# A change to a kernel

A Trainium2 kernel in raw Bass. Each change is traced through the code before it is run; then its result is given, and at the end why.

## The inputs

From the reference program:

~~~python
kernel_name = 'mk_prb_d1_jaxref_r8_bd8a87'
~~~

The reference program's inputs, by name, type and shape:

~~~text
L0_attn_x: float32 [8, 512, 128]
L0_attn_W1q: float32 [128, 128]
L0_attn_b1q: float32 [128]
L0_attn_W2q: float32 [128, 128]
L0_attn_b2q: float32 [128]
L0_attn_W1k: float32 [128, 128]
L0_attn_b1k: float32 [128]
L0_attn_W2k: float32 [128, 128]
L0_attn_b2k: float32 [128]
L0_attn_W1v: float32 [128, 128]
L0_attn_b1v: float32 [128]
L0_attn_W2v: float32 [128, 128]
L0_attn_b2v: float32 [128]
L0_attn_ln_w: float32 [128]
L0_attn_ln_b: float32 [128]
L0_ffn_Ws1: float32 [128, 512]
L0_ffn_bs1: float32 [512]
L0_ffn_Ws2: float32 [256, 128]
L0_ffn_bs2: float32 [128]
L0_ffn_We1: float32 [12, 128, 768]
L0_ffn_be1: float32 [12, 768]
L0_ffn_We2: float32 [12, 384, 128]
L0_ffn_be2: float32 [12, 128]
L0_ffn_Wr: float32 [128, 12]
L0_ffn_br: float32 [12]
~~~

## The kernel

This version passes the check below. Parts that the changes do not touch are left out, as marked.

~~~python
import concourse.bass as bass
from concourse import mybir
from contextlib import ExitStack
P = 128
BATCH, SEQ, D = 8, 512, 128
TOKENS = BATCH * SEQ
TPB = SEQ // P
TILES = TOKENS // P
E, TOP = 12, 2
HS, HR = 2 * D, 3 * D
CS, CR = HS // P, HR // P
SLOTS = 256
SUB = SLOTS // P
EXPERT_TILES = (TOP * TOKENS + E * (SLOTS - 1)) // SLOTS
ALL_SLOTS = EXPERT_TILES * SLOTS
SUBTILES = ALL_SLOTS // P
EPS = 1e-5
INV_SCALE = 1.0 / float(128 * 256) ** 0.5
INV_TAU = 1.0 / 1.5
MASKED = -3.0e38
ASSIGN = TOP * TILES
ET = E * TILES
PAIRS = BATCH // 2
E_PAIRS = EXPERT_TILES // 2
CHUNK = 8
INV_RING = 4
INV_STEPS = ASSIGN // CHUNK
RING = 2
WEIGHT_RING = 4
E_TURNS = (EXPERT_TILES - 2) // WEIGHT_RING
C_ID = 0
C_MASK = C_ID + P
C_BEFORE = C_MASK + SEQ
C_REV = C_BEFORE + P
C_TILE = C_REV + ET
C_IOTA = C_TILE + EXPERT_TILES * E
C_TOKEN = C_IOTA + P
C_ALL = C_TOKEN + ASSIGN
# ... lines 39 to 41 left out
B_ALL = B_S1 + 2 * CS
R_BR = 0
R_B2V = R_BR + E
R_LNW = R_B2V + D
R_LNB = R_LNW + D
R_BS2 = R_LNB + D
R_ALL = R_BS2 + D
W1_ALL = 2 * HR + 2 * CR
W2_ALL = CR * D + D
def block_kernel(nc, x, w1, w2, ws1, ws2, expert1, expert2, wr, consts, bias_cols, bias_rows, out):
    fp32, fp32r, fp16 = mybir.dt.float32, mybir.dt.float32r, mybir.dt.float16
    i32, u32 = mybir.dt.int32, mybir.dt.uint32
    ALU, ACT, AX = mybir.AluOpType, mybir.ActivationFunctionType, mybir.AxisListType
# ... lines 55 to 57 left out
    xn_rows = nc.dram_tensor("xn_rows", [TOKENS, D], fp32, kind="Internal").ap()
    slot_y = nc.dram_tensor("slot_y", [ALL_SLOTS, D], fp32, kind="Internal").ap()
# ... lines 60 to 64 left out
    with ctx:
        def sb(name, shape, dt=fp32):
            return ctx.enter_context(nc.sbuf_tensor(name, shape, dt))
        def sem(name):
            return ctx.enter_context(nc.semaphore(name))
        def sems(*names):
            return [sem(n) for n in names]
        x_all = sb("x_all", [P, TILES, D])
        xT_hi, xT_lo = sb("xT_hi", [P, TOKENS], fp32r), sb("xT_lo", [P, TOKENS], fp32r)
# ... lines 74 to 84 left out
        wr_sb = sb("wr_sb", [P, E])
        cst = sb("cst", [P, C_ALL])
        bcol = sb("bcol", [P, B_ALL])
# ... lines 88 to 93 left out
        before16, ones16, zeros16, iota16 = (sb(n, [P, P], fp16) for n in ("before16", "ones16", "zeros16", "iota16"))
        qbias = sb("qbias", [P, 1])
        lnb_bs2 = sb("lnb_bs2", [P, D])
        half_neg = sb("half_neg", [P, TILES])
        table_in = sb("table_in", [P, 1])
        x_stats = sb("x_stats", [P, TILES, 6])
        x_mean, x_rstd, x_shift = (sb(n, [P, TILES]) for n in ("x_mean", "x_rstd", "x_shift"))
        var_eps, diff = sb("var_eps", [P, TILES]), sb("diff", [P, TILES])
        xn_all = acc
        xnT_st = sb("xnT_st", [P, 2, SEQ])
        scratch = sb("scratch", [P, 9 * ET])
        lg, lg2, hit, total, cum, pos, ones_et = (scratch[:, n * ET:(n + 1) * ET] for n in range(7))
        picked = hit
        best = sb("best", [P, TOP, TILES])
        first = sb("first", [P, TILES])
        choice = scratch[:, 7 * ET:9 * ET].rearrange("p (k n) -> p k n", k=TOP)
        taken = sb("taken", [P, ET], fp16)
        cnt_f, tiles_f, tile_end, run_off = (sb(n, [P, E]) for n in ("cnt_f", "tiles_f", "tile_end", "run_off"))
        cnt_i, tiles_i = sb("cnt_i", [P, E], i32), sb("tiles_i", [P, E], i32)
        slot_f = sb("slot_f", [P, TOP, TILES])
        slot = sb("slot", [P, TOP, TILES], u32)
        ended = scratch[:, 2 * W1_ALL:2 * W1_ALL + EXPERT_TILES * E]
        owner_f = sb("owner_f", [P, EXPERT_TILES])
        owner = sb("owner", [P, EXPERT_TILES], i32)
        gap, ratio, denom = (sb(n, [P, TILES]) for n in ("gap", "ratio", "denom"))
        weight = sb("weight", [P, TOP, TILES])
        h_sb = sb("h_sb", [P, 2, SEQ])
        kT_st = h_sb
        gate_sb = sb("gate_sb", [P, 2, SEQ])
        sT = sb("sT", [P, 2, TPB, SEQ])
        act_sb = sT[:, 1, :, :].rearrange("p (u c) s -> p u c s", u=2)
        eact = sT[:, 0, 0:CR, :].rearrange("p c (u s) -> p u c s", u=2)
        slot_i, high_i, low_i = (sb(n, [P, ASSIGN], i32) for n in ("slot_i", "high_i", "low_i"))
        high, low16 = sb("high", [P, ASSIGN]), sb("low16", [P, ASSIGN], fp16)
        high_st, token_st = sb("high_st", [P, INV_RING, CHUNK]), sb("token_st", [P, INV_RING, CHUNK])
        low_hot = sT[:, 0, :, :].rearrange("p t s -> p (t s)").bitcast(fp16).rearrange(
            "p (n r) -> p n r", r=P)[:, 0:INV_RING * CHUNK, :].rearrange("p (u c) r -> p u c r", u=INV_RING)
        high_token = sT[:, 1, :, :].rearrange("p t s -> p (t s)").bitcast(fp16)[:, 0:INV_RING * CHUNK * SUBTILES].rearrange(
            "p (u c a) -> p u c a", u=INV_RING, a=SUBTILES)
        slot_token = sb("slot_token", [P, SUBTILES], u32)
        spare = sT[:, 1, :, :].rearrange("p t s -> p (t s)")
        e1_sb = [scratch[:, 0:W1_ALL], scratch[:, W1_ALL:2 * W1_ALL], spare[:, 2 * W2_ALL:2 * W2_ALL + W1_ALL],
                 cst[:, C_BEFORE:C_BEFORE + W1_ALL]]
        e1_hi, e1_lo = sb("e1_hi", [P, 2, 2 * HR], fp32r), sb("e1_lo", [P, 2, 2 * HR], fp32r)
        eb1 = sb("eb1", [P, 2, 2 * CR])
        e2_sb = [xnT_st[:, 0, :], xnT_st[:, 1, :], spare[:, 0:W2_ALL], spare[:, W2_ALL:2 * W2_ALL]]
        idx_st = sb("idx_st", [P, 2, SUB], u32)
        xs_sb = sb("xs_sb", [P, 2, SUB, D])
        xsT_hi, xsT_lo = sb("xsT_hi", [P, 2, SLOTS], fp32r), sb("xsT_lo", [P, 2, SLOTS], fp32r)
        egate = gate_sb[:, :, 0:SLOTS]
        ys_sb = h_sb[:, 1, :].rearrange("p (u s d) -> p u s d", u=2, d=D)
        o_stats = sb("o_stats", [P, 2 * TPB, 6])
        o_mean, o_rstd, o_shift, o_var_eps, o_diff = (sb(n, [P, 2 * TPB]) for n in ("o_mean", "o_rstd", "o_shift", "o_var_eps", "o_diff"))
        y_st = scratch[:, 0:2 * TOP * SEQ].rearrange("p (u k t d) -> p u k t d", u=2, k=TOP, d=D)
        bank = [ctx.enter_context(nc.psum_tensor(f"bank{i}", [P, 512], fp32)) for i in range(8)]
        const_in, bias_in, w1_in, w_in = sems("const_in", "bias_in", "w1_in", "w_in")
        x_in = [sem(f"x_in{q}") for q in range(4)]
        set_up, cast, w_high, w_low = sems("set_up", "cast", "w_high", "w_low")
        a_stat, a_step, a_var, a_rstd, a_shift = sems("a_stat", "a_step", "a_var", "a_rstd", "a_shift")
        a_xn, a_xn_act, a_tr, a_st, a_hi, a_lo, a_lg = sems("a_xn", "a_xn_act", "a_tr", "a_st", "a_hi", "a_lo", "a_lg")
        kept = sem("kept")
        b_h, b_gelu, b_o, b_evac = sems("b_h", "b_gelu", "b_o", "b_evac")
        r_step, r_taken, r_rank, r_slot, r_split, r_owner, r_gap, r_exp = sems(
            "r_step", "r_taken", "r_rank", "r_slot", "r_split", "r_owner", "r_gap", "r_exp")
        i_st, i_high, i_mm, i_done, i_map = sems("i_st", "i_high", "i_mm", "i_done", "i_map")
        e_x, e_st = (sems(f"{n}0", f"{n}1") for n in ("e_x", "e_st"))
# ... lines 160 to 167 left out
        f_weight, f_scaled, f_w, f_y0, f_y1, f_res, stored = sems(
            "f_weight", "f_scaled", "f_w", "f_y0", "f_y1", "f_res", "stored")
        B_ITEMS, D_ITEMS = 3 * BATCH, CS * BATCH
        def expert_tile(i, n):
            return WEIGHT_RING * i + n, n % WEIGHT_RING, i + n // WEIGHT_RING, WEIGHT_RING // 2 * i + n // 2
        SCORE_BANKS = (2, 3, 6, 7)
        SIDE_PAIRS = TILES // 2
        QT = TILES // 4
        HALF = TILES // 2
        block = ctx.enter_context(nc.Block())
        @block.sync
        def _(sp):
            for s in e_st:
                sp.sem_inc(s, 16)
            for q in range(4):
                sp.dma_start(x_all[:, q * QT:(q + 1) * QT, :], x_tiled[:, q * QT:(q + 1) * QT, :]).then_inc(x_in[q], 16)
            sp.dma_start(cst[:, :], consts).then_inc(const_in, 16)
            sp.dma_start(wr_sb[:, :], wr).then_inc(bias_in, 16)
            sp.dma_start(brow[:, :], bias_rows).then_inc(bias_in, 16)
            sp.dma_start(bcol[:, :], bias_cols).then_inc(bias_in, 16)
            for n in range(3):
                sp.dma_start(w1_sb[:, n * D:(n + 1) * D], w1[n]).then_inc(w1_in, 16)
# ... lines 190 to 197 left out
            def owner_rows(j):
                return ds(sp.value_load(owner[0:1, ds(j, 1)], min_val=0, max_val=E - 1) * P, P)
            def load_first(t):
                j, k, _, _ = t
                rows = owner_rows(j)
                if not (isinstance(j, int) and j < WEIGHT_RING):
                    sp.wait_ge(e_wlo, CR * (j - 1))
                    sp.sem_inc(wait_holder, 1)
                sp.dma_start(e1_sb[k], expert1_rows[rows, :]).then_inc(e_w1[k], 16)
            def load_second(t):
                j, k, _, _ = t
                rows = owner_rows(j)
                if not (isinstance(j, int) and j < WEIGHT_RING):
                    sp.wait_ge(e_yev, j - 1)
                    sp.sem_inc(wait_holder, 1)
                sp.dma_start(e2_sb[k], expert2_rows[rows, :]).then_inc(e_w2[k], 16)
            def store(t):
                j, k, _, _ = t
                sp.wait_ge(e_yev, j + 1 + RING)
                sp.dma_start(slot_y_tiled[:, ds(j * SUB, SUB), :], ys_sb[:, k % 2, :, :]).then_inc(e_st[k % 2], 16)
            sp.wait_ge(r_owner, 1)
            sp.wait_ge(r_slot, 1)
            for n in range(2):
                load_first(expert_tile(0, n))
            sp.wait_ge(a_lo, BATCH)
            sp.wait_ge(a_lg, BATCH)
            for n in range(2):
                load_second(expert_tile(0, n))
            sp.wait_ge(i_map, 1)
            for n in range(2, WEIGHT_RING):
                load_first(expert_tile(0, n))
                load_second(expert_tile(0, n))
            TURNS = (EXPERT_TILES - WEIGHT_RING) // WEIGHT_RING
            with sp.Fori(0, TURNS) as i:
                for n in range(WEIGHT_RING):
                    load_first(expert_tile(i, n + WEIGHT_RING))
                    store(expert_tile(i, n))
                    load_second(expert_tile(i, n + WEIGHT_RING))
            for n in range(WEIGHT_RING * TURNS, EXPERT_TILES):
# ... lines 237 to 240 left out
            def store_sums(b):
                sp.dma_start(out_tiled[:, ds(b * TPB, TPB), :], acc[:, ds(b * TPB, TPB), :]).then_inc(stored, 16)
            with sp.Fori(0, BATCH - 1) as b:
                sp.wait_ge(f_res, b + 1)
                store_sums(b)
            sp.wait_ge(f_y1, BATCH)
            store_sums(BATCH - 1)
            sp.wait_ge(stored, 16 * BATCH)
        @block.gpsimd
        def _(pool):
            nc.gpsimd.memset(half_neg[:, :], -0.5).then_inc(set_up, 1)
            nc.gpsimd.memset(ones16[:, :], 1.0).then_inc(set_up, 1)
            nc.gpsimd.memset(zeros16[:, :], 0.0).then_inc(set_up, 1)
            nc.gpsimd.memset(ones_et[:, :], 1.0).then_inc(set_up, 1)
            pool.wait_ge(set_up, 4)
            def a_root(q):
                at = slice(q * QT, (q + 1) * QT)
                pool.wait_ge(a_var, q + 1)
                nc.gpsimd.tensor_tensor(x_rstd[:, at], var_eps[:, at], half_neg[:, at], ALU.pow).then_inc(a_rstd, 1)
            def a_low(b):
                pool.wait_ge(a_hi, b + 1)
                at = slice(b * SEQ, (b + 1) * SEQ)
                nc.gpsimd.tensor_tensor(xT_lo[:, at], xnT_st[:, b % 2, :], xT_hi[:, at].bitcast(fp32), ALU.subtract).then_inc(a_lo, 1)
            a_root(0)
            a_root(1)
            a_low(0)
            a_root(2)
            a_low(1)
            a_low(2)
            a_root(3)
            for b in range(3, BATCH):
                a_low(b)
            pool.wait_ge(w_high, 1)
            nc.gpsimd.tensor_tensor(w1_lo[:, :], w1_sb[:, :], w1_hi[:, :].bitcast(fp32), ALU.subtract).then_inc(w_low, 1)
            pool.wait_ge(w_high, 3)
            nc.gpsimd.tensor_tensor(ws1_lo[:, :], ws1_sb[:, :], ws1_hi[:, :].bitcast(fp32), ALU.subtract).then_inc(w_low, 1)
            def gather_rows(j, u):
                pool.wait_ge(e_tr, j + 1)
                nc.gpsimd.tensor_copy(idx_st[:, u, :], slot_token[:, ds(j * SUB, SUB)]).then_inc(e_idx, 1)
                pool.wait_ge(e_idx, j + 1)
                pool.sem_inc(wait_holder, 1)
                for s in range(SUB):
                    nc.gpsimd.indirect_dma_start(xs_sb[:, u, s, :], None, xn_rows,
                                                 bass.IndirectOffsetOnAxis(ap=idx_st[:, u, s:s + 1], axis=0)).then_inc(e_x[u], 16)
            def prepare(i):
                at = ds(2 * i, 2)
                nc.gpsimd.tensor_tensor(acc[:, at, :], x_all[:, at, :], lnb_bs2[:, :].unsqueeze(1).to_broadcast([P, 2, D]),
                                        ALU.add).then_inc(e_side, 1)
                nc.gpsimd.tensor_tensor(v_all[:, at, :], v_all[:, at, :],
                                        brow[:, R_B2V:R_B2V + D].unsqueeze(1).to_broadcast([P, 2, D]), ALU.add).then_inc(e_side, 1)
            pool.wait_ge(i_map, 1)
            pool.wait_ge(kept, 16 * 4)
# ... lines 293 to 303 left out
            for b in range(BATCH):
                if b >= 2:
                    pool.wait_ge(f_y1, b - 1)
                for k in range(TOP):
                    for t in range(TPB):
# ... lines 309 to 311 left out
                        if b % 2 == 1 and (k, t) == (0, 2):
                            pool.wait_ge(c_var, b // 2 + 1)
                            nc.gpsimd.tensor_tensor(o_rstd[:, :], o_var_eps[:, :], half_neg[:, 0:2 * TPB], ALU.pow).then_inc(c_rstd, 1)
        @block.scalar
        def _(act):
            for s in (b_gelu, b_evac, e_xhi, e_gate, c_on, d_gate):
                act.sem_inc(s, RING)
            def a_normal(b):
                t = b * TPB + TPB - 1
                act.wait_ge(a_shift, t // QT + 1)
                nc.scalar.activation(xn_all[:, t, :], x_all[:, t, :], ACT.Identity, bias=x_shift[:, t:t + 1],
                                     scale=x_rstd[:, t:t + 1]).then_inc(a_xn_act, 1)
            def a_out(b):
                act.wait_ge(a_tr, b + 1)
                if b >= 2:
                    act.wait_ge(a_lg, b - 1)
                    act.wait_ge(a_lo, b - 1)
                nc.scalar.activation(xnT_st[:, b % 2, :], bank[4 + b % 2][:, :], ACT.Copy).then_inc(a_st, 1)
                nc.scalar.activation(xT_hi[:, b * SEQ:(b + 1) * SEQ], bank[4 + b % 2][:, :], ACT.Copy).then_inc(a_hi, 1)
            a_normal(0)
            a_normal(1)
            for b in range(BATCH - 2):
                a_normal(b + 2)
                a_out(b)
            act.wait_ge(w1_in, 16 * 3)
            nc.scalar.activation(w1_hi[:, :], w1_sb[:, :], ACT.Copy).then_inc(w_high, 1)
            for b in range(BATCH - 2, BATCH):
                a_out(b)
            act.wait_ge(bias_in, 48)
            nc.scalar.mul(qbias[:, :], bcol[:, B_2:B_2 + 1], INV_SCALE).then_inc(w_high, 1)
            act.wait_ge(w_in, 16 * 5)
            nc.scalar.activation(ws1_hi[:, :], ws1_sb[:, :], ACT.Copy).then_inc(w_high, 1)
            act.wait_ge(w_high, 3)
            def gelu(m, n, h):
                act.wait_ge(b_h, m + 1)
                act.wait_ge(b_o, m + 1)
                nc.scalar.activation(h_sb[:, h, :], bank[h][:, :], ACT.Gelu, bias=bcol[:, B_1 + n:B_1 + n + 1]).then_inc(b_gelu, 1)
            def evac(m, b, n, h):
                act.wait_ge(b_o, m + 1 + RING)
                if n == 0:
                    nc.scalar.activation(qT_all[:, ds(b * SEQ, SEQ)], bank[2 + h][:, :], ACT.Identity,
                                         bias=qbias[:, :], scale=INV_SCALE).then_inc(b_evac, 1)
                elif n == 1:
                    nc.scalar.activation(kT_all[:, ds(b * SEQ, SEQ)], bank[2 + h][:, :], ACT.Identity,
                                         bias=bcol[:, B_2 + 1:B_2 + 2]).then_inc(b_evac, 1)
                else:
                    nc.scalar.activation(v_all[:, ds(b * TPB, TPB), :],
                                         bank[2 + h][:, :].rearrange("p (t d) -> p t d", d=D), ACT.Copy).then_inc(b_evac, 1)
            def qkv_pair(i):
                for k in range(6):
                    gelu(6 * i + k, k % 3, k % 2)
                    if k:
                        evac(6 * i + k - 1, 2 * i + (k - 1) // 3, (k - 1) % 3, (k - 1) % 2)
                evac(6 * i + 5, 2 * i + 1, 2, 1)
# ... lines 366 to 368 left out
            def weight_high(t, c):
                j, k, use, _ = t
                if c == 0:
                    act.wait_ge(e_w1[k], 16 * use + 16)
                at = slice(c * 2 * P, (c + 1) * 2 * P)
                nc.scalar.activation(e1_hi[:, k % 2, at], e1_sb[k][:, at], ACT.Copy).then_inc(e_whi, 1)
            def rows_high(t):
                j, u = t[0], t[1] % 2
                act.wait_ge(e_tr, j + 1 + RING)
                nc.scalar.activation(xsT_hi[:, u, :], bank[2 + u][:, 0:SLOTS], ACT.Copy).then_inc(e_xhi, 1)
            def expert_gates(t, after):
                j, u = t[0], t[1] % 2
                for c in range(CR):
                    m = CR * j + c
                    g = (CR * u + c) % 2
                    act.wait_ge(e_g, m + 1)
                    act.wait_ge(e_act, m + 1)
                    nc.scalar.activation(egate[:, g, :], bank[4 + g][:, 0:SLOTS], ACT.Gelu,
                                         bias=eb1[:, u, CR + c:CR + c + 1]).then_inc(e_gate, 1)
                    if after:
                        if c == 1:
                            rows_high(after)
                        weight_high(after, c)
            act.wait_ge(r_gap, 1)
            nc.scalar.activation(ratio[:, :], gap[:, :], ACT.Exp, scale=INV_TAU).then_inc(r_exp, 1)
            for c in range(CR):
                weight_high(expert_tile(0, 0), c)
            qkv_pair(PAIRS - 1)
            rows_high(expert_tile(0, 0))
            expert_gates(expert_tile(0, 0), expert_tile(0, 1))
            with act.Fori(0, E_TURNS) as i:
                for n in range(1, 1 + WEIGHT_RING):
                    expert_gates(expert_tile(i, n), expert_tile(i, n + 1))
            for n in range(1 + WEIGHT_RING * E_TURNS, EXPERT_TILES):
                expert_gates(expert_tile(0, n), expert_tile(0, n + 1) if n + 1 < EXPERT_TILES else None)
            def scale_rows(b, u, turn, k):
                act.wait_ge(gathered[u][k], 16 * TPB * turn + 16 * TPB)
                for t in range(TPB):
                    last = nc.scalar.activation(y_st[:, u, k, t, :], y_st[:, u, k, t, :], ACT.Copy,
                                                scale=weight[:, k, ds(b * TPB + t, 1)])
                last.then_inc(f_scaled, 1)
            def keys(b, u):
                act.wait_ge(c_o, b + 1)
                nc.scalar.activation(kT_st[:, u, :], kT_all[:, ds(b * SEQ, SEQ)], ACT.Copy).then_inc(c_k, 1)
            def shared_gate(i, k):
                m = 2 * CS * i + k
                c = k % CS
                act.wait_ge(d_g, m + 1)
                act.wait_ge(d_act, m + 1)
                nc.scalar.activation(gate_sb[:, k % 2, :], bank[4 + k % 2][:, :], ACT.Gelu,
                                     bias=bcol[:, B_S1 + CS + c:B_S1 + CS + c + 1]).then_inc(d_gate, 1)
            def attention_rows(i, u):
                act.wait_ge(c_shift, i + 1)
                for t in range(TPB):
                    s = u * TPB + t
                    last = nc.scalar.activation(on_all[:, ds((2 * i + u) * TPB + t, 1), :].rearrange("p a d -> p (a d)"),
                                                bank[u][:, t * D:(t + 1) * D], ACT.Identity,
                                                bias=o_shift[:, s:s + 1], scale=o_rstd[:, s:s + 1])
                last.then_inc(c_on, 1)
            def tail_turn(i, first, last):
                if not first:
                    for k in range(TOP):
                        scale_rows(2 * i - 1, 1, i - 1, k)
                shared_gate(i, 0)
                if not last:
                    keys(2 * i + 2, 0)
                    keys(2 * i + 3, 1)
                shared_gate(i, 1)
                scale_rows(2 * i, 0, i, 0)
                shared_gate(i, 2)
                scale_rows(2 * i, 0, i, 1)
                shared_gate(i, 3)
                attention_rows(i, 0)
                attention_rows(i, 1)
            act.wait_ge(f_weight, 1)
            act.wait_ge(e_side, 2 * SIDE_PAIRS)
            keys(0, 0)
            act.wait_ge(e_st[0], 16 * (EXPERT_TILES - E_PAIRS) + 16)
            act.wait_ge(e_st[1], 16 * E_PAIRS + 16)
            keys(1, 1)
            tail_turn(0, True, False)
# ... lines 450 to 455 left out
        def _(dve):
            steps = [0]
            def step(ins):
                steps[0] += 1
                ins.then_inc(r_step, 1)
                dve.wait_ge(r_step, steps[0])
            def moments(stats, mean, var, dif, counter, base, made):
                even, odd = stats[:, :, 1], stats[:, :, 4]
                nc.vector.tensor_tensor(mean, even, odd, ALU.add).then_inc(counter, 1)
                nc.vector.tensor_tensor(dif, even, odd, ALU.subtract).then_inc(counter, 1)
                nc.vector.tensor_tensor(var, stats[:, :, 2], stats[:, :, 5], ALU.add).then_inc(counter, 1)
                dve.wait_ge(counter, base + 3)
                nc.vector.tensor_tensor(dif, dif, dif, ALU.mult).then_inc(counter, 1)
                nc.vector.tensor_scalar(var, var, 1.0 / D, EPS, ALU.mult, ALU.add).then_inc(counter, 1)
                nc.vector.tensor_scalar(mean, mean, 0.5, None, ALU.mult).then_inc(counter, 1)
                dve.wait_ge(counter, base + 6)
                nc.vector.scalar_tensor_tensor(var, dif, 0.25, var, ALU.mult, ALU.add).then_inc(made, 1)
            for s in (e_act, e_xlo, e_yev, c_mask, d_act, d_acc):
                dve.sem_inc(s, RING)
            dve.sem_inc(e_wlo, RING * CR)
            def a_stats(q):
                dve.wait_ge(x_in[q], 16)
                for t in range(q * QT, (q + 1) * QT):
                    last = nc.vector.bn_stats(x_stats[:, t, :], x_all[:, t, :])
                last.then_inc(a_stat, 1)
                dve.wait_ge(a_stat, q + 1)
                at = slice(q * QT, (q + 1) * QT)
                moments(x_stats[:, at, :], x_mean[:, at], var_eps[:, at], diff[:, at], a_step, 6 * q, a_var)
            def a_normal(q):
                at = slice(q * QT, (q + 1) * QT)
                dve.wait_ge(a_rstd, q + 1)
                nc.vector.scalar_tensor_tensor(x_shift[:, at], x_mean[:, at], -1.0, x_rstd[:, at], ALU.mult, ALU.mult).then_inc(a_shift, 1)
                for b in (2 * q, 2 * q + 1):
                    for t in range(b * TPB, (b + 1) * TPB - 1):
                        last = nc.vector.tensor_scalar(xn_all[:, t, :], x_all[:, t, :], x_mean[:, t:t + 1], x_rstd[:, t:t + 1],
                                                       ALU.subtract, ALU.mult)
                    last.then_inc(a_xn, 1)
# ... lines 493 to 503 left out
            nc.vector.tensor_copy(iota16[:, :], cst[:, C_IOTA:C_IOTA + P]).then_inc(cast, 1)
            nc.vector.tensor_tensor(lnb_bs2[:, :], brow[:, R_LNB:R_LNB + D], brow[:, R_BS2:R_BS2 + D], ALU.add).then_inc(cast, 1)
            def et(ap):
                return ap.rearrange("p (e t) -> p e t", t=TILES)
            def te(ap):
                return ap.rearrange("p (e t) -> p t e", t=TILES)
            def over_e(ap):
                return ap.unsqueeze(1).to_broadcast([P, E, TILES])
            def over_t(ap):
                return ap.unsqueeze(2).to_broadcast([P, E, TILES])
            dve.wait_ge(a_lg, BATCH)
            step(nc.vector.tensor_tensor(et(lg[:, :]), bank[6][:, 0:ET].rearrange("p (t e) -> p e t", e=E),
                                         over_t(brow[:, R_BR:R_BR + E]), ALU.add))
            src = lg
            for k in range(TOP):
# ... lines 519 to 523 left out
                if k == 0:
                    step(nc.vector.scalar_tensor_tensor(lg2[:, :], choice[:, 0, :], MASKED, lg[:, :], ALU.mult, ALU.add))
                    src = lg2
            nc.vector.tensor_tensor(taken[:, :], choice[:, 0, :], choice[:, 1, :], ALU.add).then_inc(r_taken, 1)
            nc.vector.tensor_tensor(gap[:, :], best[:, 1, :], best[:, 0, :], ALU.subtract).then_inc(r_gap, 1)
            dve.wait_ge(set_up, 4)
            dve.wait_ge(r_rank, 2)
            step(nc.vector.tensor_copy(total[:, :], bank[7][:, 0:ET]))
# ... lines 532 to 544 left out
            step(nc.vector.tensor_reduce(owner_f[:, :], ended[:, :].rearrange("p (j e) -> p j e", e=E), AX.X, ALU.add))
            nc.vector.tensor_scalar(owner[:, :], owner_f[:, :], float(E - 1), None, ALU.min).then_inc(r_owner, 1)
            step(nc.vector.tensor_tensor(pos[:, :], total[:, :], bank[6][:, 0:ET], ALU.add))
            step(nc.vector.tensor_tensor(et(pos[:, :]), et(pos[:, :]), over_t(run_off[:, :]), ALU.add))
# ... lines 549 to 552 left out
            step(nc.vector.tensor_copy(slot_i[:, :], slots))
            nc.vector.tensor_scalar(low_i[:, :], slot_i[:, :], P - 1, None, ALU.bitwise_and).then_inc(r_step, 1)
            step(nc.vector.tensor_scalar(high_i[:, :], slot_i[:, :], P.bit_length() - 1, None, ALU.arith_shift_right))
            steps[0] += 1
            dve.wait_ge(r_step, steps[0])
            nc.vector.tensor_copy(low16[:, :], low_i[:, :]).then_inc(r_split, 1)
            nc.vector.tensor_copy(high[:, :], high_i[:, :]).then_inc(r_split, 1)
            nc.vector.tensor_copy(slot[:, :, :], slot_f[:, :, :]).then_inc(r_slot, 1)
            dve.wait_ge(r_split, 2)
            with dve.Fori(0, INV_STEPS // INV_RING) as i:
                for u in range(INV_RING):
                    q = INV_RING * i + u
                    dve.wait_ge(i_mm, q + 1)
                    nc.vector.tensor_copy(high_st[:, u, :], high[:, ds(q * CHUNK, CHUNK)]).then_inc(i_st, 1)
                    nc.vector.tensor_copy(token_st[:, u, :], token[:, ds(q * CHUNK, CHUNK)]).then_inc(i_st, 1)
                    nc.vector.tensor_tensor(low_hot[:, u, :, :], iota16[:, :].unsqueeze(1).to_broadcast([P, CHUNK, P]),
                                            low16[:, ds(q * CHUNK, CHUNK)].unsqueeze(2).to_broadcast([P, CHUNK, P]),
                                            ALU.is_equal)
                    dve.wait_ge(i_st, 2 * q + 2)
                    for c in range(CHUNK):
                        last = nc.vector.tensor_scalar(high_token[:, u, c, :], iota16[:, 0:SUBTILES], high_st[:, u, c:c + 1],
                                                       token_st[:, u, c:c + 1], ALU.is_equal, ALU.mult)
                    last.then_inc(i_high, 1)
            dve.wait_ge(i_done, 1)
            nc.vector.tensor_scalar(slot_token[:, :], bank[4][:, 0:SUBTILES], float(TOKENS // 2), None, ALU.add).then_inc(i_map, 1)
            dve.wait_ge(r_exp, 1)
            step(nc.vector.tensor_scalar(denom[:, :], ratio[:, :], 1.0, None, ALU.add))
            step(nc.vector.reciprocal(weight[:, 0, :], denom[:, :]))
            nc.vector.tensor_tensor(weight[:, 1, :], ratio[:, :], weight[:, 0, :], ALU.mult).then_inc(f_weight, 1)
            def weight_low(t, c):
                j, k, use, _ = t
                if c == 0:
                    dve.wait_ge(e_w1[k], 16 * use + 16)
                    nc.vector.tensor_copy(eb1[:, k % 2, :], e1_sb[k][:, 2 * HR:W1_ALL])
                dve.wait_ge(e_whi, CR * j + c + 1)
                at = slice(c * 2 * P, (c + 1) * 2 * P)
                nc.vector.tensor_tensor(e1_lo[:, k % 2, at], e1_sb[k][:, at], e1_hi[:, k % 2, at].bitcast(fp32),
                                        ALU.subtract).then_inc(e_wlo, 1)
            def rows_low(t):
                j, u = t[0], t[1] % 2
                dve.wait_ge(e_xhi, j + 1 + RING)
                nc.vector.tensor_tensor(xsT_lo[:, u, :], bank[2 + u][:, 0:SLOTS], xsT_hi[:, u, :].bitcast(fp32),
                                        ALU.subtract).then_inc(e_xlo, 1)
            def expert_act(t, after):
                j, u = t[0], t[1] % 2
                for c in range(CR):
# ... lines 599 to 602 left out
                    nc.vector.scalar_tensor_tensor(eact[:, u, c, :], bank[6 + g][:, 0:SLOTS], eb1[:, u, c:c + 1],
                                                   egate[:, g, :], ALU.add, ALU.mult).then_inc(e_act, 1)
                    if after:
                        if c == 0:
# ... lines 607 to 610 left out
            def expert_rows(t):
                j, k, _, pair = t
                u = k % 2
                dve.wait_ge(e_y, j + 1 + RING)
                dve.wait_ge(e_st[u], 16 * pair + 16)
                for s in range(SUB):
                    last = nc.vector.tensor_tensor(ys_sb[:, u, s, :], bank[u][:, s * D:(s + 1) * D], e2_sb[k][:, CR * D:W2_ALL], ALU.add)
                last.then_inc(e_yev, 1)
# ... lines 619 to 630 left out
            def scores_out(i, k):
                u, j = k // TPB, k % TPB
                w = SEQ - j * P
                dve.wait_ge(c_s, 2 * TPB * i + k + 1)
                nc.vector.tensor_tensor(sT[:, u, j, 0:w], bank[SCORE_BANKS[k % 4]][:, 0:w], mask[:, 0:w], ALU.mult).then_inc(c_mask, 1)
            def row_stats(b, u):
                dve.wait_ge(c_o, b + 1 + RING)
                for t in range(TPB):
                    last = nc.vector.bn_stats(o_stats[:, u * TPB + t, :], bank[u][:, t * D:(t + 1) * D])
                last.then_inc(c_stat, 1)
            def shared_act(i, k):
                m = 2 * CS * i + k
                c = k % CS
                dve.wait_ge(d_a, m + 1)
                dve.wait_ge(d_gate, m + 1 + RING)
                if c == 0:
                    dve.wait_ge(d_y, 2 * i + k // CS + 1)
                nc.vector.scalar_tensor_tensor(act_sb[:, k // CS, c, :], bank[6 + k % 2][:, :], bcol[:, B_S1 + c:B_S1 + c + 1],
                                               gate_sb[:, k % 2, :], ALU.add, ALU.mult).then_inc(d_act, 1)
            def add_attention(b, before_experts=False):
                at = ds(b * TPB, TPB)
                dve.wait_ge(c_on, b + 1 + RING)
                nc.vector.tensor_tensor(on_all[:, at, :], on_all[:, at, :],
                                        brow[:, R_LNW:R_LNW + D].unsqueeze(1).to_broadcast([P, TPB, D]), ALU.mult).then_inc(f_w, 1)
                dve.wait_ge(f_w, b + 1)
                if not before_experts:
                    dve.wait_ge(f_y1, b + 1)
                dve.wait_ge(d_acc, b + 1 + RING)
                nc.vector.tensor_tensor(acc[:, at, :], acc[:, at, :], on_all[:, at, :], ALU.add).then_inc(f_res, 1)
            def add_shared(b, u):
                at = ds(b * TPB, TPB)
                dve.wait_ge(d_y, b + 1 + RING)
                if u == 0:
                    dve.wait_ge(f_y1, b + 1)
                nc.vector.tensor_tensor(acc[:, at, :], acc[:, at, :], bank[2 + u][:, :].rearrange("p (t d) -> p t d", d=D),
                                        ALU.add).then_inc(d_acc, 1)
            def add_experts(b, u, last=False):
                at = ds(b * TPB, TPB)
                if last:
                    dve.wait_ge(f_res, b + 1)
                elif u == 1:
                    dve.wait_ge(d_acc, b + 1 + RING)
                for k, done in enumerate((f_y0, f_y1)):
                    dve.wait_ge(f_scaled, TOP * b + k + 1)
                    if k == 1:
                        dve.wait_ge(f_y0, b + 1)
                    nc.vector.tensor_tensor(acc[:, at, :], acc[:, at, :], y_st[:, u, k, :, :], ALU.add).then_inc(done, 1)
            def tail_turn(i, first):
                for k in range(2 * TPB):
                    scores_out(i, k)
                if not first:
                    add_attention(2 * i - 2)
                row_stats(2 * i, 0)
                if not first:
                    add_experts(2 * i - 1, 1)
                row_stats(2 * i + 1, 1)
                dve.wait_ge(c_stat, 2 * i + 2)
                moments(o_stats[:, :, :], o_mean[:, :], o_var_eps[:, :], o_diff[:, :], c_step, 6 * i, c_var)
                shared_act(i, 0)
                shared_act(i, 1)
                dve.wait_ge(c_rstd, i + 1)
                nc.vector.scalar_tensor_tensor(o_shift[:, :], o_mean[:, :], -1.0, o_rstd[:, :], ALU.mult, ALU.mult).then_inc(c_shift, 1)
                shared_act(i, 2)
                shared_act(i, 3)
                add_experts(2 * i, 0)
                add_shared(2 * i, 0)
                add_shared(2 * i + 1, 1)
                if not first:
                    add_attention(2 * i - 1)
            dve.wait_ge(e_side, 2 * SIDE_PAIRS)
            tail_turn(0, True)
            with dve.Fori(1, PAIRS) as i:
                tail_turn(i, False)
            add_attention(BATCH - 2)
            add_attention(BATCH - 1, True)
            add_experts(BATCH - 1, 1, True)
        @block.tensor
        def _(pe):
            mm = nc.tensor.matmul
            for s in (b_o, e_tr, e_y, c_o, d_y):
                pe.sem_inc(s, RING)
            pe.sem_inc(i_mm, INV_RING)
            def split_mm(dst, w_high, w_low, x_high, x_low):
                mm(dst, w_high, x_high, start=True, stop=False)
                mm(dst, w_high, x_low, start=False, stop=False)
                return mm(dst, w_low, x_high, start=False, stop=True)
            pe.wait_ge(const_in, 16)
            pe.wait_ge(bias_in, 48)
            def logits(b):
                pe.wait_ge(a_st, b + 1)
                for t in range(TPB):
                    last = mm(bank[6][:, (b * TPB + t) * E:(b * TPB + t + 1) * E], xnT_st[:, b % 2, t * P:(t + 1) * P], wr_sb[:, :],
                              start=True, stop=True)
                last.then_inc(a_lg, 1)
            for b in range(BATCH):
                pe.wait_ge(a_xn, b + 1)
                pe.wait_ge(a_xn_act, b + 1)
                if b >= 2:
                    pe.wait_ge(a_hi, b - 1)
                for t in range(TPB):
                    last = nc.tensor.transpose(bank[4 + b % 2][:, t * P:(t + 1) * P], xn_all[:, b * TPB + t, :], ident)
                last.then_inc(a_tr, 1)
                if b:
                    logits(b - 1)
            logits(BATCH - 1)
            def hidden(m, b, n, h):
                pe.wait_ge(b_gelu, m + 1)
                split_mm(bank[h][:, :], w1_hi[:, n * D:(n + 1) * D], w1_lo[:, n * D:(n + 1) * D],
                         xT_hi[:, ds(b * SEQ, SEQ)], xT_lo[:, ds(b * SEQ, SEQ)]).then_inc(b_h, 1)
            def second(m, n, h):
                pe.wait_ge(b_gelu, m + 1 + RING)
                pe.wait_ge(b_evac, m + 1)
                if n < 2:
                    mm(bank[2 + h][:, :], w2_sb[:, n, :], h_sb[:, h, :], start=True, stop=True).then_inc(b_o, 1)
                else:
                    for t in range(TPB):
                        last = mm(bank[2 + h][:, t * D:(t + 1) * D], h_sb[:, h, t * P:(t + 1) * P], w2_sb[:, n, :],
                                  start=True, stop=True)
                    last.then_inc(b_o, 1)
            def qkv_pair(i, between=None):
                for k in range(6):
                    hidden(6 * i + k, 2 * i + k // 3, k % 3, k % 2)
                    if k:
                        second(6 * i + k - 1, (k - 1) % 3, (k - 1) % 2)
                    if between:
                        between(i, k)
                second(6 * i + 5, 2, 1)
            def ranks(i, k):
                if k == 4:
                    pe.wait_ge(r_taken, 1)
                    pe.wait_ge(cast, 2)
                    pe.wait_ge(set_up, 4)
                    mm(bank[6][:, 0:ET], before16[:, :], taken[:, :], start=True, stop=True).then_inc(r_rank, 1)
                    mm(bank[7][:, 0:ET], ones16[:, :], taken[:, :], start=True, stop=True).then_inc(r_rank, 1)
            def invert(i, k):
                if k < INV_RING:
                    pe.wait_ge(i_high, INV_RING * (i - INV_FROM) + k + 1)
                    for c in range(CHUNK):
                        last = mm(bank[4][:, 0:SUBTILES], low_hot[:, k, c, :], high_token[:, k, c, :], start=False, stop=False)
                    last.then_inc(i_mm, 1)
            pe.wait_ge(w_low, 1)
            pe.wait_ge(a_lo, BATCH)
            INV_FROM = PAIRS - INV_STEPS // INV_RING
            qkv_pair(0, ranks)
            for i in range(1, INV_FROM):
                qkv_pair(i)
            mm(bank[4][:, 0:SUBTILES], zeros16[:, :], zeros16[:, 0:SUBTILES], start=True, stop=False)
            with pe.Fori(INV_FROM, PAIRS) as i:
                qkv_pair(i, invert)
            mm(bank[4][:, 0:SUBTILES], zeros16[:, :], zeros16[:, 0:SUBTILES], start=False, stop=True).then_inc(i_done, 1)
            def slot_transposes(t):
                j, k, _, pair = t
                u = k % 2
                pe.wait_ge(e_x[u], 16 * SUB * pair + 16 * SUB)
                pe.wait_ge(e_xlo, j + 1)
                for s in range(SUB):
                    last = nc.tensor.transpose(bank[2 + u][:, s * P:(s + 1) * P], xs_sb[:, u, s, :], ident)
                last.then_inc(e_tr, 1)
            def expert_up(t, c):
# ... lines 790 to 796 left out
                at = slice((2 * c + 1) * P, (2 * c + 2) * P)
                split_mm(bank[4 + g][:, 0:SLOTS], e1_hi[:, u, at], e1_lo[:, u, at], xsT_hi[:, u, :], xsT_lo[:, u, :]).then_inc(e_g, 1)
                pe.wait_ge(e_act, m + 1)
                at = slice(2 * c * P, (2 * c + 1) * P)
                split_mm(bank[6 + g][:, 0:SLOTS], e1_hi[:, u, at], e1_lo[:, u, at], xsT_hi[:, u, :], xsT_lo[:, u, :]).then_inc(e_a, 1)
            def expert_down(t, c):
                j, k, use, _ = t
                u = k % 2
                if c == 0:
                    pe.wait_ge(e_w2[k], 16 * use + 16)
                    pe.wait_ge(e_yev, j + 1)
                pe.wait_ge(e_act, CR * j + c + 1 + RING)
                for s in range(SUB):
                    last = mm(bank[u][:, s * D:(s + 1) * D], eact[:, u, c, s * P:(s + 1) * P], e2_sb[k][:, c * D:(c + 1) * D],
                              start=(c == 0 and s == 0), stop=(c == CR - 1 and s == SUB - 1))
                if c == CR - 1:
                    last.then_inc(e_y, 1)
            def expert(t, before, after):
                for c in range(CR):
                    expert_up(t, c)
                    if c == 1 and after:
                        slot_transposes(after)
                    if before:
                        expert_down(before, c)
# ... lines 821 to 832 left out
            def scores(i, k):
# ... lines 834 to 843 left out
                mm(bank[SCORE_BANKS[k % 4]][:, 0:SEQ - j * P], kT_st[:, u, j * P:(j + 1) * P],
                   qT_all[:, ds(b * SEQ + j * P, SEQ - j * P)], start=True, stop=True).then_inc(c_s, 1)
            def attend(i, u):
                b = 2 * i + u
                pe.wait_ge(c_mask, 2 * TPB * i + TPB * (u + 1) + RING)
                pe.wait_ge(c_on, b + 1)
                for t in range(TPB):
                    for j in range(t + 1):
                        last = mm(bank[u][:, t * D:(t + 1) * D], sT[:, u, j, (t - j) * P:(t - j + 1) * P],
                                  v_all[:, ds(b * TPB + j, 1), :].rearrange("p a d -> p (a d)"), start=(j == 0), stop=(j == t))
                last.then_inc(c_o, 1)
            def shared_up(i, k):
                m = 2 * CS * i + k
                c = k % CS
                at = ds((2 * i + k // CS) * SEQ, SEQ)
                pe.wait_ge(d_gate, m + 1)
                cols = slice(HS + c * P, HS + (c + 1) * P)
                split_mm(bank[4 + k % 2][:, :], ws1_hi[:, cols], ws1_lo[:, cols], xT_hi[:, at], xT_lo[:, at]).then_inc(d_g, 1)
                pe.wait_ge(d_act, m + 1)
                cols = slice(c * P, (c + 1) * P)
                split_mm(bank[6 + k % 2][:, :], ws1_hi[:, cols], ws1_lo[:, cols], xT_hi[:, at], xT_lo[:, at]).then_inc(d_a, 1)
            def shared_down(i, u):
                pe.wait_ge(d_act, 2 * CS * i + CS * (u + 1) + RING)
                pe.wait_ge(c_mask, 2 * TPB * (i + 1) + RING)
                for t in range(TPB):
                    for c in range(CS):
                        last = mm(bank[2 + u][:, t * D:(t + 1) * D], act_sb[:, u, c, t * P:(t + 1) * P], ws2_sb[:, c, :],
                                  start=(c == 0), stop=(c == CS - 1))
                last.then_inc(d_y, 1)
# ... lines 873 to 885 left out
def kernel(**inputs):
# ... lines 887 to 889 left out
    def a(name):
        return np.ascontiguousarray(inputs["L0_" + name])
# ... lines 892 to 900 left out
    c[:, C_TOKEN:C_ALL] = np.tile(np.arange(TILES), TOP)[None, :] * P + row - TOKENS // 2
# ... lines 902 to 915 left out
    args = [nc.dram_tensor(f"in_{n}", v.shape, mybir.dt.from_np(v.dtype), kind="ExternalInput").ap() for n, v in arrays.items()]
    out = nc.dram_tensor("out_0", (BATCH, SEQ, D), mybir.dt.float32, kind="ExternalOutput").ap()
# ... lines 918 to 921 left out
~~~

## The check

Each version is built for the chip and then run in the instruction-level simulator with its race detector on. The run must end, and the outputs must be finite and agree with the reference within bounds. A version can fail by a data race, a semaphore race, a deadlock, NaN or inf, wrong values, a read of memory that it has not written, or a refusal by the build. The simulator fills memory that was never written with NaN and refuses most reads of bytes that still belong to an earlier tile. The race detector takes semaphore waits and drains, with what follows from them, as order. Queue order serves between TensorE's matmuls and transposes, except in the row-tile case below; on another engine it does not order a compute instruction's write after an earlier compute instruction's read, whatever the distance. It also counts as data races, when nothing orders them, two engines on one PSUM bank and 32-partition quadrant, reads included; two matmuls from different row tiles of one tiling mode into one bank and quadrant; and two Pool instructions in which different Q7 cores both read or both write the same 16 partitions, the cores being counted from each operand's start partition. A wait on an engine's compute instruction covers its earlier compute instructions. Most reads of SBUF or PSUM bytes last written under another tensor's name are refused, padding included.

## Change 1, to the kernel above

~~~diff
--- before.py
+++ after.py
@@ -23,6 +23,7 @@
 PAIRS = BATCH // 2
 E_PAIRS = EXPERT_TILES // 2
 CHUNK = 8
+WARM = 48
 INV_RING = 4
 INV_STEPS = ASSIGN // CHUNK
 RING = 2
@@ -100,7 +101,6 @@
         x_mean, x_rstd, x_shift = (sb(n, [P, TILES]) for n in ("x_mean", "x_rstd", "x_shift"))
         var_eps, diff = sb("var_eps", [P, TILES]), sb("diff", [P, TILES])
         xn_all = acc
-        xnT_st = sb("xnT_st", [P, 2, SEQ])
         scratch = sb("scratch", [P, 9 * ET])
         lg, lg2, hit, total, cum, pos, ones_et = (scratch[:, n * ET:(n + 1) * ET] for n in range(7))
         picked = hit
@@ -121,6 +121,7 @@
         kT_st = h_sb
         gate_sb = sb("gate_sb", [P, 2, SEQ])
         sT = sb("sT", [P, 2, TPB, SEQ])
+        xnT = [sT[:, b // TPB, b % TPB, :] for b in range(BATCH)]
         act_sb = sT[:, 1, :, :].rearrange("p (u c) s -> p u c s", u=2)
         eact = sT[:, 0, 0:CR, :].rearrange("p c (u s) -> p u c s", u=2)
         slot_i, high_i, low_i = (sb(n, [P, ASSIGN], i32) for n in ("slot_i", "high_i", "low_i"))
@@ -136,7 +137,8 @@
                  cst[:, C_BEFORE:C_BEFORE + W1_ALL]]
         e1_hi, e1_lo = sb("e1_hi", [P, 2, 2 * HR], fp32r), sb("e1_lo", [P, 2, 2 * HR], fp32r)
         eb1 = sb("eb1", [P, 2, 2 * CR])
-        e2_sb = [xnT_st[:, 0, :], xnT_st[:, 1, :], spare[:, 0:W2_ALL], spare[:, W2_ALL:2 * W2_ALL]]
+        e2_first = sb("e2_first", [P, 2, W2_ALL])
+        e2_sb = [e2_first[:, 0, :], e2_first[:, 1, :], spare[:, 0:W2_ALL], spare[:, W2_ALL:2 * W2_ALL]]
         idx_st = sb("idx_st", [P, 2, SUB], u32)
         xs_sb = sb("xs_sb", [P, 2, SUB, D])
         xsT_hi, xsT_lo = sb("xsT_hi", [P, 2, SLOTS], fp32r), sb("xsT_lo", [P, 2, SLOTS], fp32r)
@@ -219,11 +221,10 @@
             sp.wait_ge(r_slot, 1)
             for n in range(2):
                 load_first(expert_tile(0, n))
-            sp.wait_ge(a_lo, BATCH)
-            sp.wait_ge(a_lg, BATCH)
             for n in range(2):
                 load_second(expert_tile(0, n))
             sp.wait_ge(i_map, 1)
+            sp.wait_ge(e_x[0], 16 * SUB)
             for n in range(2, WEIGHT_RING):
                 load_first(expert_tile(0, n))
                 load_second(expert_tile(0, n))
@@ -260,18 +261,19 @@
             def a_low(b):
                 pool.wait_ge(a_hi, b + 1)
                 at = slice(b * SEQ, (b + 1) * SEQ)
-                nc.gpsimd.tensor_tensor(xT_lo[:, at], xnT_st[:, b % 2, :], xT_hi[:, at].bitcast(fp32), ALU.subtract).then_inc(a_lo, 1)
+                nc.gpsimd.tensor_tensor(xT_lo[:, at], xnT[b], xT_hi[:, at].bitcast(fp32), ALU.subtract).then_inc(a_lo, 1)
             a_root(0)
             a_root(1)
             a_low(0)
             a_root(2)
             a_low(1)
-            a_low(2)
             a_root(3)
-            for b in range(3, BATCH):
+            for b in range(2, BATCH - 2):
                 a_low(b)
             pool.wait_ge(w_high, 1)
             nc.gpsimd.tensor_tensor(w1_lo[:, :], w1_sb[:, :], w1_hi[:, :].bitcast(fp32), ALU.subtract).then_inc(w_low, 1)
+            for b in range(BATCH - 2, BATCH):
+                a_low(b)
             pool.wait_ge(w_high, 3)
             nc.gpsimd.tensor_tensor(ws1_lo[:, :], ws1_sb[:, :], ws1_hi[:, :].bitcast(fp32), ALU.subtract).then_inc(w_low, 1)
             def gather_rows(j, u):
@@ -323,19 +325,18 @@
                                      scale=x_rstd[:, t:t + 1]).then_inc(a_xn_act, 1)
             def a_out(b):
                 act.wait_ge(a_tr, b + 1)
-                if b >= 2:
-                    act.wait_ge(a_lg, b - 1)
-                    act.wait_ge(a_lo, b - 1)
-                nc.scalar.activation(xnT_st[:, b % 2, :], bank[4 + b % 2][:, :], ACT.Copy).then_inc(a_st, 1)
+                nc.scalar.activation(xnT[b], bank[4 + b % 2][:, :], ACT.Copy).then_inc(a_st, 1)
                 nc.scalar.activation(xT_hi[:, b * SEQ:(b + 1) * SEQ], bank[4 + b % 2][:, :], ACT.Copy).then_inc(a_hi, 1)
             a_normal(0)
             a_normal(1)
-            for b in range(BATCH - 2):
+            for b in range(BATCH - 4):
                 a_normal(b + 2)
                 a_out(b)
             act.wait_ge(w1_in, 16 * 3)
             nc.scalar.activation(w1_hi[:, :], w1_sb[:, :], ACT.Copy).then_inc(w_high, 1)
-            for b in range(BATCH - 2, BATCH):
+            for b in range(BATCH - 4, BATCH):
+                if b + 2 < BATCH:
+                    a_normal(b + 2)
                 a_out(b)
             act.wait_ge(bias_in, 48)
             nc.scalar.mul(qbias[:, :], bcol[:, B_2:B_2 + 1], INV_SCALE).then_inc(w_high, 1)
@@ -389,11 +390,12 @@
                         if c == 1:
                             rows_high(after)
                         weight_high(after, c)
-            act.wait_ge(r_gap, 1)
-            nc.scalar.activation(ratio[:, :], gap[:, :], ACT.Exp, scale=INV_TAU).then_inc(r_exp, 1)
             for c in range(CR):
                 weight_high(expert_tile(0, 0), c)
             qkv_pair(PAIRS - 1)
+            act.wait_ge(r_gap, 1)
+            nc.scalar.activation(ratio[:, :], gap[:, :], ACT.Exp, scale=INV_TAU).then_inc(r_exp, 1)
+            nc.scalar.activation(table_in[:, :], bcol[:, 0:1], ACT.Gelu)
             rows_high(expert_tile(0, 0))
             expert_gates(expert_tile(0, 0), expert_tile(0, 1))
             with act.Fori(0, E_TURNS) as i:
@@ -559,6 +561,7 @@
             nc.vector.tensor_copy(high[:, :], high_i[:, :]).then_inc(r_split, 1)
             nc.vector.tensor_copy(slot[:, :, :], slot_f[:, :, :]).then_inc(r_slot, 1)
             dve.wait_ge(r_split, 2)
+            dve.wait_ge(a_lo, BATCH)
             with dve.Fori(0, INV_STEPS // INV_RING) as i:
                 for u in range(INV_RING):
                     q = INV_RING * i + u
@@ -575,10 +578,6 @@
                     last.then_inc(i_high, 1)
             dve.wait_ge(i_done, 1)
             nc.vector.tensor_scalar(slot_token[:, :], bank[4][:, 0:SUBTILES], float(TOKENS // 2), None, ALU.add).then_inc(i_map, 1)
-            dve.wait_ge(r_exp, 1)
-            step(nc.vector.tensor_scalar(denom[:, :], ratio[:, :], 1.0, None, ALU.add))
-            step(nc.vector.reciprocal(weight[:, 0, :], denom[:, :]))
-            nc.vector.tensor_tensor(weight[:, 1, :], ratio[:, :], weight[:, 0, :], ALU.mult).then_inc(f_weight, 1)
             def weight_low(t, c):
                 j, k, use, _ = t
                 if c == 0:
@@ -697,6 +696,10 @@
                 add_shared(2 * i + 1, 1)
                 if not first:
                     add_attention(2 * i - 1)
+            dve.wait_ge(r_exp, 1)
+            step(nc.vector.tensor_scalar(denom[:, :], ratio[:, :], 1.0, None, ALU.add))
+            step(nc.vector.reciprocal(weight[:, 0, :], denom[:, :]))
+            nc.vector.tensor_tensor(weight[:, 1, :], ratio[:, :], weight[:, 0, :], ALU.mult).then_inc(f_weight, 1)
             dve.wait_ge(e_side, 2 * SIDE_PAIRS)
             tail_turn(0, True)
             with dve.Fori(1, PAIRS) as i:
@@ -714,12 +717,16 @@
                 mm(dst, w_high, x_high, start=True, stop=False)
                 mm(dst, w_high, x_low, start=False, stop=False)
                 return mm(dst, w_low, x_high, start=False, stop=True)
+            pe.wait_ge(set_up, 3)
+            pe.wait_ge(x_in[1], 16)
+            for _ in range(WARM):
+                mm(bank[7][:, 0:P], zeros16[:, :], zeros16[:, :], start=True, stop=True)
             pe.wait_ge(const_in, 16)
             pe.wait_ge(bias_in, 48)
             def logits(b):
                 pe.wait_ge(a_st, b + 1)
                 for t in range(TPB):
-                    last = mm(bank[6][:, (b * TPB + t) * E:(b * TPB + t + 1) * E], xnT_st[:, b % 2, t * P:(t + 1) * P], wr_sb[:, :],
+                    last = mm(bank[6][:, (b * TPB + t) * E:(b * TPB + t + 1) * E], xnT[b][:, t * P:(t + 1) * P], wr_sb[:, :],
                               start=True, stop=True)
                 last.then_inc(a_lg, 1)
             for b in range(BATCH):
@@ -735,6 +742,8 @@
             logits(BATCH - 1)
             def hidden(m, b, n, h):
                 pe.wait_ge(b_gelu, m + 1)
+                if n == 0:
+                    pe.wait_ge(a_lo, b + 1)
                 split_mm(bank[h][:, :], w1_hi[:, n * D:(n + 1) * D], w1_lo[:, n * D:(n + 1) * D],
                          xT_hi[:, ds(b * SEQ, SEQ)], xT_lo[:, ds(b * SEQ, SEQ)]).then_inc(b_h, 1)
             def second(m, n, h):
@@ -756,7 +765,7 @@
                         between(i, k)
                 second(6 * i + 5, 2, 1)
             def ranks(i, k):
-                if k == 4:
+                if k == RANKS_AT:
                     pe.wait_ge(r_taken, 1)
                     pe.wait_ge(cast, 2)
                     pe.wait_ge(set_up, 4)
@@ -769,7 +778,7 @@
                         last = mm(bank[4][:, 0:SUBTILES], low_hot[:, k, c, :], high_token[:, k, c, :], start=False, stop=False)
                     last.then_inc(i_mm, 1)
             pe.wait_ge(w_low, 1)
-            pe.wait_ge(a_lo, BATCH)
+            RANKS_AT = 3
             INV_FROM = PAIRS - INV_STEPS // INV_RING
             qkv_pair(0, ranks)
             for i in range(1, INV_FROM):
~~~

### Trace

1. Hunks in order.
- `WARM = 48` added.
- `xnT_st` removed.
- `xnT[b] = sT[:, b//4, b%4, :]`: eight slices cover all of `sT`.
- `e2_first` [P,2,512] replaces `xnT_st` in `e2_sb[0..1]`, same size.
- SP: waits `a_lo`, `a_lg` dropped; `e_x[0] >= 32` added.
- Pool: `a_low` reads `xnT[b]`; `a_low(6,7)` move after `w1_lo`.
- ACT: `a_out` writes `xnT[b]` without waits on `a_lg`, `a_lo`; the `w1_hi` copy moves earlier.
- ACT: Exp moves after `qkv_pair(3)`; a Gelu into `table_in` is added.
- DVE: `a_lo >= 8` before the invert loop; the `weight` block moves to before the tail.
- PE: 48 warm matmuls into `bank[7]`; `logits` reads `xnT[b]`; `hidden` waits `a_lo >= b+1` at n == 0; `ranks` at k == 3; the wait `a_lo >= 8` removed.

2. `xnT` aliasing `sT`. Each b has its own slice, written once by `a_out(b)`, so no ring wait is needed. `logits(b)` waits `a_st >= b+1`. `a_low(b)` waits `a_hi >= b+1`, raised by the later ACT copy, which covers the earlier one. Who overwrites these bytes next? `low_hot` takes 4·8·128 fp16 = 8192 B, all of `sT[:,0]` (xnT 0..3). EXPERT_TILES = (8192+3060)//256 = 43, SUBTILES = 86, so `high_token` takes 32·86·2 = 5504 B of `sT[:,1]` (xnT 4..6). DVE writes both after `wait_ge(a_lg, 8)` (PE readers) and the new `wait_ge(a_lo, 8)` (Pool readers). Later writers (`spare` loads after `i_map`, `eact`, `scores_out`) follow the invert loop. All accesses are under the name `sT`. Both reader sets are covered.

3. The `bank[4 + b%2]` ring. PE's transpose b waits `a_hi >= b-1`, unchanged, and both ACT reads of b-2 are covered. The dropped waits did not guard this bank.

4. Deadlock in phase A. ACT order: normal 0, 1; (normal 2, out 0) ... (normal 5, out 3); `w1_hi`; normal 6, out 4; normal 7, out 5; out 6; out 7. `a_normal(b)` needs `a_shift >= (4b+3)//8+1`: b=2 needs 2, b=4 needs 3, b=6 needs 4. Pool: root 0, root 1, low 0, root 2, low 1, root 3. low 0 needs out 0, which needs normal 2, shift 2, root 1: earlier. normal 4 needs root 2, after low 0: fine. low 1 needs out 1 (normal 3, shift 2). root 3 follows, needed by normal 6. lows 2..5 need outs 2..5, which do not depend on `w1_lo`. `w_high >= 1` comes after out 3. The DVE driver lines 493 to 503 are left out; root 3 comes earlier than before, which only loosens what DVE waits on. No cycle.

5. `w_high` order: `w1_hi` (1), `qbias` (2), `ws1_hi` (3), all on ACT, unchanged. `w_low` 1 is still `w1_lo`. `a_lo` counts b in order 0..7, all on Pool.

6. PE without `a_lo >= 8`. `hidden` b: n == 0 at k = 0 and 3, with b = 2i and 2i+1. Waits run 1, 2, then 3, 4, up to 7, 8, covering `xT_lo[b]` and, through Pool's `a_hi` wait, `xT_hi[b]`. n = 1, 2 follow the same wait. Inside `pe.Fori(2, 4)` (INV_STEPS = 8, INV_FROM = 2) b is a register expression, n a Python int; `b_gelu >= m+1` has the same form. What else hung on the removed wait? The zero matmul into `bank[4]` with `start=True` after pair 1 needs ACT's read of `bank[4]` in `a_out(6)` finished. PE waited `a_st >= 8` in `logits(7)`; that instruction is the first copy of out 7, after both copies of out 6. Covered. `bank[5]` is read by the `a_hi` copy of out 7 and is next written in `expert_up`, long after `b_gelu` waits on later ACT work. `w2_sb`: `b_gelu` follows ACT's `w_in` wait. `shared_up` follows `a_lo >= 8` in trip i = 3.

7. Ranks at k == 3. It writes `bank[6]` after `r_taken`, a DVE instruction after the read of the logits. DVE reaches `r_taken` needing `a_lg >= 8` only among printed waits, not hidden 4. No new cycle.

8. DVE's `a_lo >= 8`: lows 6, 7 need `a_hi` 7, 8 and `w_high >= 1`, none behind DVE's invert loop.

9. Warm matmuls. `set_up >= 3`: four Pool memsets increment in sequence; `zeros16` is third. Is this a semaphore race? All increments come from one engine, each at the completion of an instruction over all 128 partitions. The Trainium skill, GPSIMD Engine Reference, says an instruction completes when all eight cores are done and that each core starts the next one after its share of the current one, so the third completion cannot come from the fourth memset ahead of the third. The same counting serves `a_rstd` and `a_lo`. `zeros16` is fp16 in SBUF, output fp32 [128,128] in PSUM: legal. Next access to `bank[7]` is the PE ranks matmul, queue order, same row tile; DVE reads it after `r_rank >= 2`. `x_in[1] >= 16` has a single DMA.

10. SP. `e2_first` has no earlier user, so the dropped waits go with nothing needed; it is written by `load_second` and read after `e_w2[k]`. New `e_x[0] >= 32`: two gathers for tile 0 add 16 each. Can tile 2's gathers help meet 32? `gather_rows(2, 0)` waits `e_tr >= 3`; preload 2, so it needs transposes of tile 0, which wait `e_x[0] >= 32` themselves. So 32 is met only by tile 0's two DMAs. Deadlock: gather 0 needs `i_map`, `kept >= 64` and `e_tr >= 1` (preloaded), not the later SP loads. The issuer of `kept` and Pool lines 293 to 303 are left out.

11. Moved Exp. `gap`, `ratio` are own tensors; `r_gap` is raised early. `ratio` is read after `r_exp`. `weight` is written after DVE's expert work; ACT waits `f_weight >= 1` after all `expert_gates`. Does DVE's expert work need ACT past that wait? It needs `e_gate`, `e_xhi`, `e_whi`, all before. `steps` remains a Python count outside loops; `r_step` continues from its last value. Did anything lean on `r_exp`? It preceded `weight_high(0)` on ACT and so covered none of the expert work.

12. Gelu into `table_in`. It reads `bcol[:, 0:1]` after ACT's `bias_in >= 48`. `table_in` was declared before; a possible earlier write lies in omitted lines (366 to 368 on ACT). An earlier ACT write there would be followed by `qkv_pair(3)`, whose `b_h`/`b_o` waits depend on `b_gelu` increments of later ACT instructions, which cover it. No printed line reads it. Its neighbours, Exp and `rows_high`, touch other bytes. It carries no increment; later ACT increments cover it.

13. Weighing. No certain fault was found. The riskiest new access is DVE's write of `low_hot`/`high_token` over `xnT`, closed by `dve.wait_ge(a_lo, BATCH)` and `dve.wait_ge(a_lg, BATCH)`. Residual risk lies in omitted lines around `table_in` and `kept`. The forecast is a pass.

Verdict before the run: it passes the check (chance of passing: 80 in 100).

### Result

The version passed the check.

## Why change 1 passed

A near version failed with a data race:

~~~text
RaceCondition: Single-core race (core 0)
WRITE(sT) without proper synchronization with prior op READ(sT) which is Pool instruction #21, but this WRITE is only synchronized with Pool instructions through #20.
Prior Instruction I-615 :  PL TensorTensor wait:S[a_hi]>=7 out=[dt.float32r@xT_lo_set+3072:[[4096, 128], [1, 512]]] in=[dt.float32@sT_set+3072:[[4096, 128], [1, 512]], dt.float32@xT_hi_set+3072:[[4096, 128], [1, 512]]] op=AluOpType.subtract  update:S[a_lo]++1
[cut]
~~~

From that version to this one:

~~~diff
--- before.py
+++ after.py
@@ -562,4 +562,5 @@
             nc.vector.tensor_copy(slot[:, :, :], slot_f[:, :, :]).then_inc(r_slot, 1)
             dve.wait_ge(r_split, 2)
+            dve.wait_ge(a_lo, BATCH)
             with dve.Fori(0, INV_STEPS // INV_RING) as i:
                 for u in range(INV_RING):
~~~

The change removes `xnT_st` and places the eight slices `xnT[b] = sT[:, b // TPB, b % TPB, :]` over all of `sT`. DVE's invert loop later writes `low_hot` (8192 B per partition, `xnT[0..3]`) and `high_token` (32·86·2 = 5504 B, reaching `xnT[4..6]`) into those bytes. Pool reads them in `a_low`, and `a_low(6)` and `a_low(7)` now run after the `w1_lo` subtraction. PE's `pe.wait_ge(a_lo, BATCH)`, which ordered these reads ahead of DVE through `r_rank`, is gone. Before the ranks at k == 3, PE's waits on Pool go no further than `a_lo >= 2` and `w_low >= 1`, which covers Pool through `w1_lo`, after `a_low(5)`.

The near version's message matches: I-615 waits `a_hi>=7` and reads `sT_set+3072`, which is `a_low(6)` on `xnT[6]`, Pool #21, while the write is synchronised only through #20, likely `w1_lo`. The writer is not named; it is likely `high_token[:, 2, 7, :]`, the first write into `xnT[6]` (bytes 3956 to 4127 of `sT[:, 1]`, where `xnT[6]` starts at 4096).

The rule comes from the check and the message: a write after another engine's read needs a semaphore chain. The added `dve.wait_ge(a_lo, BATCH)` covers all eight Pool reads, and `dve.wait_ge(a_lg, BATCH)` covers PE's reads in `logits`.

The trace in hindsight. Step 2 decided it: it sized `low_hot` at 8192 B and `high_token` at 5504 B, found the overlap with `xnT`, and closed it with the `a_lo` and `a_lg` waits. Step 6 listed what hung on the removed `pe.wait_ge(a_lo, BATCH)` but did not name the chain through `r_rank` that had carried Pool's reads to DVE. Steps 4, 10 and 12 rested on left-out lines (the DVE phase A order, the issuer of `kept`, earlier writes of `table_in`). The pass settles those doubts for the simulator, along with the `set_up >= 3` and `e_x[0] >= 32` waits; a chip was not run.

To carry over. When a staging buffer is moved into a tensor that another engine later overwrites, list every reader of the moved bytes and find the wait that orders each before the first overwrite. Do this again when a wait on another engine is loosened, since it may have carried that order indirectly.
